# A change to a kernel

A Trainium2 kernel in raw Bass. Each change is traced through the code before it is run; then its result is given, and at the end why.

## The inputs

From the reference program:

~~~python
kernel_name = 'mk_macaron_d1_jaxref_r8_098fc4'
~~~

The reference program's inputs, by name, type and shape:

~~~text
L0_attn_x: float32 [1, 2048, 128]
L0_attn_W_qkv: float32 [384, 128]
L0_attn_b_qkv: float32 [384]
L0_ffn_group_centroids: float32 [8, 128]
L0_ffn_expert_centroids: float32 [32, 128]
L0_ffn_bias: float32 [32]
L0_ffn_wg: float32 [32, 128, 256]
L0_ffn_wu: float32 [32, 128, 256]
L0_ffn_wd: float32 [32, 256, 128]
L0_ffn_sg: float32 [128, 256]
L0_ffn_su: float32 [128, 256]
L0_ffn_sd: float32 [256, 128]
~~~

## The kernel

This version passes the check below. Parts that the changes do not touch are left out, as marked.

~~~python
from contextlib import ExitStack
import numpy as np
import concourse.bass as bass
from concourse import mybir
F32 = mybir.dt.float32
U32 = mybir.dt.uint32
ALU = mybir.AluOpType
ACT = mybir.ActivationFunctionType
AX = mybir.AxisListType
P = 128
D = 128
TOKENS = 2048
TILES = TOKENS // P
GT = 4
GROUPS = TILES // GT
GW = GT * P
E = 32
NG = 8
EPG = E // NG
K = 4
H = 256
HC = H // P
CAP = max(1, int(TOKENS / E * K * 1.25))
# ... lines 24 to 26 left out
SLOTS = E * CAP
FAR = 1 << 16
ROW = D + 2
# ... lines 30 to 35 left out
FILLS = 8
XB = 8
WB = 4
C_IDENT, C_TRI, C_STRICT, C_ONES, C_BLOCK = (i * P for i in range(5))
# ... lines 40 to 58 left out
    for at, t in ((C_COS, cos), (C_SIN, sin)):
# ... lines 60 to 62 left out
def macaron(nc, x, consts, places, wqkv, bqkv, cents, ebias, ew, sgu, sd, out):
    x_t = x.rearrange("(t p) d -> p t d", p=P)
    out_t = out.rearrange("(t p) d -> p t d", p=P)
    with ExitStack() as ctx:
        def sb(name, shape, dt=F32):
            return ctx.enter_context(nc.sbuf_tensor(name, shape, dt))
        def sem(name):
            return ctx.enter_context(nc.semaphore(name))
        slots = [nc.dram_tensor(f"slots{f}", [SLOTS, ROW], F32, kind="Internal").ap() for f in range(2)]
        routed = [nc.dram_tensor(f"routed{f}", [TOKENS * K, D], F32, kind="Internal").ap() for f in range(2)]
        bank = [ctx.enter_context(nc.psum_tensor(f"bank{i}", [P, 512], F32)) for i in range(8)]
        cst = sb("cst", [P, C_ALL])
        plc = sb("plc", [P, TILES * K], U32)
        w_qkv = sb("w_qkv", [P, 3 * D])
        b_qkv = sb("b_qkv", [P, 3 * D])
        cen = sb("cen", [NG + E, D])
        cen_sq = sb("cen_sq", [NG + E, D])
        cen_n = sb("cen_n", [NG + E, 4])
        cenT = sb("cenT", [P, P])
# ... lines 82 to 99 stand in the diff
        es = sb("es", [P, GT, E])
        g8 = sb("g8", [P, GT, 8])
        gi8 = sb("gi8", [P, GT, 8], U32)
        gif = sb("gif", [P, GT, K])
        geq = sb("geq", [P, GT * K, NG])
        gm = sb("gm", [P, GT, NG])
        pen = sb("pen", [P, GT, NG])
# ... lines 107 to 121 left out
        seen = sb("seen", [P, GT + 1, E])
        pe_ = sb("pe_", [P, GT * K, E])
# ... lines 124 to 131 stand in the diff
        eg = sb("eg", [P, HC, CAP])
        eh = [sb(f"eh{b}", [P, HC, CAP]) for b in range(2)]
        eo = [sb(f"eo{b}", [P, ST, D]) for b in range(2)]
        yk = sb("yk", [P, GROUPS * GT * K * D])
# ... lines 136 to 148 left out
        ident = cst[:, C_IDENT:C_IDENT + P]
        tri = cst[:, C_TRI:C_TRI + P]
        strict = cst[:, C_STRICT:C_STRICT + P]
        ones = cst[:, C_ONES:C_ONES + P]
# ... lines 153 to 176 stand in the diff
            return ap.unsqueeze(axis).to_broadcast(shape)
        def expert(f, i, d):
# ... lines 179 to 200 stand in the diff
                nc.vector.tensor_scalar(ve[kind][:], mv[kind][:, :, 1], LN_EPS, None, ALU.add).then_inc(S[f"var_eps_{kind}"], 1)
                dve.wait_ge(S[f"var_eps_{kind}"], n + 1)
                nc.vector.reciprocal(sq[kind][:, 0, :], ve[kind][:]).then_inc(S[f"var_inv_{kind}"], 1)
                dve.wait_ge(S[f"var_inv_{kind}"], n + 1)
# ... lines 205 to 231 stand in the diff
                    i = nc.vector.max(g8[:, j, :], sc[:, j, 0:NG])
                i.then_inc(S["g_top"], 1)
                dve.wait_ge(S["g_top"], q + 1)
                dve.sem_inc(passed["dve"], 1)
                for j in range(GT):
                    i = nc.vector.max_index(gi8[:, j, :], g8[:, j, :], sc[:, j, 0:NG])
                i.then_inc(S["g_idx"], 1)
                dve.wait_ge(S["g_idx"], q + 1)
                nc.vector.tensor_copy(gif[:], gi8[:, :, 0:K]).then_inc(S["g_idxf"], 1)
                dve.wait_ge(S["g_idxf"], q + 1)
                nc.vector.tensor_tensor(geq[:], bc(gif[:].rearrange("p j k -> p (j k)"), 2, NG),
                                        bc(iota[:, 0:NG], 1, GT * K), ALU.is_equal).then_inc(S["g_eq"], 1)
                dve.wait_ge(S["g_eq"], q + 1)
                nc.vector.tensor_reduce(gm[:], geq[:].rearrange("p (j k) g -> p j g k", k=K), AX.X,
                                        ALU.add).then_inc(S["g_mask"], 1)
                dve.wait_ge(S["g_mask"], q + 1)
                nc.vector.tensor_scalar(pen[:], gm[:], 1e9, -1e9, ALU.mult, ALU.add).then_inc(S["g_pen"], 1)
                dve.wait_ge(S["es_ready"], q + 1)
                nc.vector.tensor_tensor(mk0[:], es[:].rearrange("p j (g e) -> p (j g) e", e=EPG),
                                        bc(gm[:].rearrange("p j g -> p (j g)"), 2, EPG), ALU.mult).then_inc(S["mk_half"], 1)
                dve.wait_ge(S["mk_half"], q + 1)
                dve.wait_ge(S["g_pen"], q + 1)
                nc.vector.tensor_tensor(mk[:], mk0[:], bc(pen[:].rearrange("p j g -> p (j g)"), 2, EPG),
                                        ALU.add).then_inc(S["mk_ready"], 1)
                dve.wait_ge(S["mk_ready"], q + 1)
                dve.sem_inc(passed["dve"], 1)
                mkj = mk[:].rearrange("p (j g) e -> p j (g e)", j=GT)
                for j in range(GT):
                    i = nc.vector.max(v8[:, j, :], mkj[:, j, :])
                i.then_inc(S["v_top"], 1)
                dve.wait_ge(S["v_top"], q + 1)
                dve.sem_inc(passed["dve"], 1)
                for j in range(GT):
                    i = nc.vector.max_index(vi8[:, j, :], v8[:, j, :], mkj[:, j, :])
                i.then_inc(S["v_idx"], 1)
                nc.vector.tensor_tensor(dlt[:], v8[:, :, 0:K], v8[:, :, 0:1].to_broadcast([P, GT, K]),
                                        ALU.subtract).then_inc(S["delta"], 1)
            def route_counts(q):
# ... lines 270 to 272 left out
                nc.vector.tensor_tensor(oh[:], bc(eif[:].rearrange("p j k -> p (j k)"), 2, E),
                                        bc(iota, 1, GT * K), ALU.is_equal).then_inc(S["hot"], 1)
                dve.wait_ge(S["hot"], q + 1)
                nc.vector.tensor_reduce(cnt[:], oh[:].rearrange("p (j k) e -> p j e k", k=K), AX.X,
                                        ALU.add).then_inc(S["count"], 1)
                dve.wait_ge(S["count"], q + 1)
                dve.wait_ge(S["seen_ready"], (GT + 1) * q + AHEAD)
                for j in range(GT):
# ... lines 281 to 291 stand in the diff
                dve.wait_ge(S["e_den"], q + 1)
                nc.vector.reciprocal(rden[:], den[:]).then_inc(S["e_rden"], 1)
                dve.wait_ge(S["e_num"], q + 1)
                dve.wait_ge(S["e_rden"], q + 1)
                nc.vector.tensor_tensor(ex[:], num[:], rden[:], ALU.mult).then_inc(S["e_exp"], 1)
                dve.wait_ge(S["e_exp"], q + 1)
                nc.vector.tensor_reduce(sm[:], ex[:], AX.X, ALU.add).then_inc(S["e_sum"], 1)
                dve.wait_ge(S["e_sum"], q + 1)
                nc.vector.reciprocal(rsm[:], sm[:]).then_inc(S["e_rsum"], 1)
                dve.wait_ge(S["prefix_out"], q + 1)
                nc.vector.tensor_tensor(
                    pe_[:].rearrange("p (j k) e -> p j k e", k=K), oh[:].rearrange("p (j k) e -> p j k e", k=K),
                    bc(bank[6][:, 0:GT * E].rearrange("p (j e) -> p j e", j=GT), 2, K),
                    ALU.mult).then_inc(S["pos_part"], 1)
                dve.wait_ge(S["pos_part"], q + 1)
                nc.vector.tensor_copy(seen[:, 0, :], seen[:, GT, :]).then_inc(S["seen_ready"], 1)
                nc.vector.tensor_reduce(pos[:], pe_[:], AX.X, ALU.add).then_inc(S["pos_ready"], 1)
                dve.wait_ge(S["pos_ready"], q + 1)
                nc.vector.tensor_scalar(far[:], pos[:], float(CAP), float(FAR), ALU.is_ge, ALU.mult).then_inc(S["far_ready"], 1)
                nc.vector.scalar_tensor_tensor(out=slot0[:], in0=eif[:].rearrange("p j k -> p (j k)"), scalar=float(CAP),
# ... lines 312 to 343 stand in the diff
                        e = E * f + 2 * i + b
                        dve.wait_ge(S["e_gate_act"], e + 1)
                        dve.wait_ge(S["e_up_out"], e + 1)
                        for c in range(HC):
                            m = nc.vector.tensor_tensor(eh[b][:, c, :], eg[:, c, :], bank[3 + c][:, 0:CAP], ALU.mult)
# ... lines 349 to 356 stand in the diff
                dve.wait_ge(S["y_sum"], n + 1)
                dve.wait_ge(S["base_ready"], GROUPS * (f + 1) + AHEAD)
                xr = xres_of(g)
                nc.vector.tensor_tensor(xr, xr, y1[:], ALU.add).then_inc(S["x1_ready"], 1)
# ... lines 361 to 366 left out
                nc.vector.tensor_tensor(qkv[b][:], bank[1][:, 0:3 * D], b_qkv[:], ALU.add).then_inc(S["qkv_biased"], 1)
# ... lines 368 to 403 left out
            def attention(g, j, behind, ahead):
# ... lines 405 to 418 left out
                if j == 0:
                    if ahead:
                        dve.wait_ge(S["x1_ready"], g + 2)
                        dve.sem_inc(passed["dve"], 1)
                        norm_stats("a", g + 1, g + 1)
# ... lines 424 to 430 stand in the diff
                        apply_f(q, g - 1)
# ... lines 432 to 449 stand in the diff
            nc.vector.memset(zeros[:], 0.0).then_inc(S["empty_set"], 1)
            nc.vector.memset(seen[:], 0.0).then_inc(S["empty_set"], 1)
            nc.vector.memset(state[:], 0.0).then_inc(S["empty_set"], 1)
            nc.vector.memset(cenT[:], 0.0).then_inc(S["empty_set"], 1)
# ... lines 454 to 460 stand in the diff
            dve.wait_ge(S["cen_root"], 1)
            nc.vector.tensor_scalar(cen_n[:, 2:3], cen_n[:, 1:2], 1e-12, None, ALU.max).then_inc(S["cen_inv0"], 1)
            dve.wait_ge(S["cen_inv0"], 1)
            nc.vector.reciprocal(cen_n[:, 3:4], cen_n[:, 2:3]).then_inc(S["cen_inv"], 1)
            dve.wait_ge(S["cen_inv"], 1)
            nc.vector.tensor_scalar(cen_sq[:], cen[:], cen_n[:, 3:4], None, ALU.mult).then_inc(S["cen_scaled"], 1)
            dve.wait_ge(S["cen_turned"], 1)
            nc.vector.tensor_copy(cenT[:, 0:NG + E], bank[2][:, 0:NG + E]).then_inc(S["cenT_ready"], 1)
# ... lines 469 to 476 stand in the diff
            dve.wait_ge(S["empty_set"], 9)
            combine(0, 0)
            dve.wait_ge(S["x1_ready"], 1)
            norm_stats("a", 0, 0)
# ... lines 481 to 486 left out
            with dve.Fori(1, GROUPS - 1) as g:
                for j in range(GT):
                    attention(g, j, True, True)
            for j in range(GT):
# ... lines 491 to 499 stand in the diff
            def roots(kind, n):
# ... lines 501 to 530 stand in the diff
                nc.scalar.activation(vp[b][:].rearrange("p (h x) -> p h x", h=HEADS)[:, :, 0:DH],
                                     qkv[b][:, 2 * D:].rearrange("p (h e) -> p h e", h=HEADS),
                                     ACT.Copy).then_inc(S["vp_ready"], 1)
            def attention(g, j, behind, ahead):
                q = g + (GROUPS - 1)
                t = GT * g + j
                if is_tile(g, j + 1):
                    act.wait_ge(S["qk_turned"], t + 2)
                    nc.scalar.activation(qkT[(j + 1) % 2][:], bank[2][:, 0:2 * P], ACT.Copy).then_inc(S["qkT_ready"], 1)
                    spread_values(g, j + 1)
                if j == 0:
                    if ahead:
                        roots("a", g + 1)
                    if behind:
                        roots("f", q)
                if j == 1:
                    if ahead:
# ... lines 548 to 560 stand in the diff
                act.wait_ge(S["e_up_out"], e - 1 if d else E * f)
                nc.scalar.activation(xbT[d % 2][:], bank[0][:, 0:CAP], ACT.Copy).then_inc(S["xT_ready"], 1)
# ... lines 563 to 577 left out
            def experts(f):
# ... lines 579 to 586 left out
                with act.Fori(0, E // XB - 1) as i:
# ... lines 588 to 592 left out
            for name in ("xfT_ready_a", "xfT_ready_f", "qkT_ready", "e_scaled", "rows_x", "oT_ready"):
# ... lines 594 to 601 stand in the diff
            attention(0, -1, False, False)
            for j in range(GT):
                attention(0, j, False, True)
            with act.Fori(1, GROUPS - 1) as g:
                for j in range(GT):
# ... lines 607 to 656 stand in the diff
                pe.wait_ge(S["xT_ready"], e)
                for t, m in enumerate(SIZES):
                    a = nc.tensor.transpose(bank[0][:, t * P:t * P + m], xb[d % XB][0:m, t, 0:D], ident[0:m, 0:m])
# ... lines 660 to 717 left out
            def attention(g, j, behind, ahead):
# ... lines 719 to 726 left out
                    nc.tensor.transpose(bank[2][:, P:2 * P], qk[b][:, D:], ident).then_inc(S["qk_turned"], 1)
# ... lines 728 to 736 left out
                if after:
                    pe.wait_ge(S["qkT_ready"], t + 2 + AHEAD)
                    nc.tensor.matmul(bank[2][:, 0:D], qk[b][:, D:], qkv[b][:, 2 * D:], start=True,
# ... lines 740 to 742 left out
                if j == 1:
# ... lines 744 to 750 stand in the diff
                    if j == 2 and behind:
                        pe.wait_ge(S["scores_n"], q + 1)
                    pe.wait_ge(S["oT_ready"], t + AHEAD)
                    pe.wait_ge(S["x2_ready"], t - 1 + AHEAD)
                    nc.tensor.transpose(bank[6][:, 0:D], oT[:], ident).then_inc(S["attn_out"], 1)
# ... lines 756 to 759 left out
                    weigh_values(g, j, 2)
# ... lines 761 to 771 stand in the diff
                    weigh_values(g, j, 3)
# ... lines 773 to 779 stand in the diff
            pe.wait_ge(S["empty_set"], 8)
            pe.wait_ge(S["cen_scaled"], 1)
# ... lines 782 to 789 stand in the diff
            turn("a", 0)
# ... lines 791 to 794 left out
            with pe.Fori(1, GROUPS - 1) as g:
                for j in range(GT):
                    attention(g, j, True, True)
# ... lines 798 to 819 stand in the diff
                for t, m in enumerate(SIZES):
                    pool.indirect_dma_start(
                        routed[f], bass.IndirectOffsetOnAxis(ap=xb[d][:].bitcast(U32)[0:m, t, D + 1:D + 2], axis=0),
                        eo[d % 2][0:m, t, :], None, bounds_check=last_place, oob_is_err=False).then_inc(s_sc[d], 16)
                if not (f == 0 and isinstance(i, int) and d == 0):
# ... lines 825 to 836 stand in the diff
            with pool.Fori(1, E // XB) as i:
                for d in range(XB):
# ... lines 839 to 845 stand in the diff
            with pool.Fori(1, E // XB) as i:
# ... lines 847 to 849 left out
        def _(sp):
            def load_weights(b, e):
                sp.dma_start(w_e[b][:], ew[bass.ds(e, 1), :, :].rearrange("e p n -> (e p) n")).then_inc(s_w[b], 16)
            def load_slots(f, b, e):
                src = slots[f]
                sp.dma_start(xb[b][:, 0:FULL, :], src[bass.ds(e * CAP, FULL * P), :].rearrange("(t p) r -> p t r", p=P)
# ... lines 856 to 866 stand in the diff
            sp.dma_start(xres[:].rearrange("p (t d) -> p t d", t=TILES), x_t).then_inc(S["x_in"], 16)
            sp.dma_start(w_sgu[:], sgu).then_inc(S["small_in"], 16)
            sp.dma_start(w_sd[:].rearrange("p (c d) -> p c d", c=HC), sd.rearrange("(c p) d -> p c d", p=P)).then_inc(S["small_in"], 16)
            sp.dma_start(w_qkv[:], wqkv).then_inc(S["small_in"], 16)
            sp.dma_start(b_qkv[:], bqkv.to_broadcast([P, 3 * D])).then_inc(S["small_in"], 16)
            sp.dma_start(e_bias[:], ebias.to_broadcast([P, E])).then_inc(S["small_in"], 16)
            sp.wait_ge(S["empty_set"], 8)
            for c in range(FILLS):
                fill_slots(0, c)
            for f in range(2):
                if f == 0:
                    sp.wait_ge(S["slot_ready"], 2)
                    for c in range(FILLS):
# ... lines 880 to 886 stand in the diff
                    for c in range(2):
                        fill_slots(1, c)
                        fill_routed(1, c)
                with sp.Fori(0, E // XB - 1) as i:
                    for d in range(XB):
                        sp.wait_ge(S["e_down"], expert(f, i, d) + 1)
                        sp.sem_inc(passed["sp"], 1)
                        load_weights(d % WB, expert(0, i, d) + WB)
                        sp.wait_ge(s_sc[d], sent_count(f, i, d))
                        sp.sem_inc(passed["sp"], 1)
# ... lines 897 to 901 left out
                for d in range(XB - WB):
                    sp.wait_ge(S["e_down"], E * f + E - XB + d + 1)
# ... lines 904 to 915 stand in the diff
                        sp.sem_inc(passed["sp"], 1)
                        sp.dma_start(out_t[:, bass.ds(g * GT, GT), :], xres_of(g)).then_inc(S["out_sent"], 16)
            sp.wait_ge(S["out_sent"], 16 * GROUPS)
# ... lines 919 to 944 left out
~~~

## The check

Each version is built for the chip and then run in the instruction-level simulator with its race detector on. The run must end, and the outputs must be finite and agree with the reference within bounds. A version can fail by a data race, a semaphore race, a deadlock, NaN or inf, wrong values, a read of memory that it has not written, or a refusal by the build. The simulator fills memory that was never written with NaN and refuses most reads of bytes that still belong to an earlier tile.

## Change 1, to the kernel above

~~~diff
--- before.py
+++ after.py
@@ -82,18 +82,19 @@
         e_bias = sb("e_bias", [P, E])
         w_sgu = sb("w_sgu", [P, 2 * H])
         w_sd = sb("w_sd", [P, HC * D])
-        zeros = sb("zeros", [P, 8 * D])
-        empty = sb("empty", [P, 10 * ROW])
+        zeros = sb("zeros", [P, D])
+        empty = sb("empty", [P, ROW])
         xres = sb("xres", [P, TILES * D])
-        st = {k: sb(f"st_{k}", [P, GT, 6]) for k in "af"}
-        mv = {k: sb(f"mv_{k}", [P, GT, 2]) for k in "af"}
-        ve = {k: sb(f"ve_{k}", [P, GT]) for k in "af"}
-        sq = {k: sb(f"sq_{k}", [P, 2, GT]) for k in "af"}
-        rs = {k: sb(f"rs_{k}", [P, 2, GT]) for k in "af"}
+        span = {"a": GT, "f": GT, "i": TILES}
+        st = {k: sb(f"st_{k}", [P, n, 6]) for k, n in span.items()}
+        mv = {k: sb(f"mv_{k}", [P, n, 2]) for k, n in span.items()}
+        ve = {k: sb(f"ve_{k}", [P, n]) for k, n in span.items()}
+        sq = {k: sb(f"sq_{k}", [P, 2, n]) for k, n in span.items()}
+        rs = {k: sb(f"rs_{k}", [P, 2, n]) for k, n in span.items()}
         xf = {k: sb(f"xf_{k}", [P, GT, D]) for k in "af"}
         xfT = {k: sb(f"xfT_{k}", [P, GW]) for k in "af"}
-        rn0 = sb("rn0", [P, GT])
-        rn = sb("rn", [P, GT])
+        rn0 = {k: sb(f"rn0_{k}", [P, span[k]]) for k in "fi"}
+        rn = {k: sb(f"rn_{k}", [P, span[k]]) for k in "fi"}
         gs = sb("gs", [P, HC, GW])
         hs = sb("hs", [P, HC, GW])
         sc = sb("sc", [P, GT, NG + E])
@@ -124,8 +125,8 @@
         pos = sb("pos", [P, GT * K])
         far = sb("far", [P, GT * K])
         slot0 = sb("slot0", [P, GT * K])
-        slot = sb("slot", [P, GT * K], U32)
-        rows = sb("rows", [P, GT, K, ROW])
+        slot = [sb(f"slot_index{b}", [P, GT * K], U32) for b in range(2)]
+        rows0 = sb("rows0", [P, GT, K, ROW])
         w_e = [sb(f"w_e{b}", [P, 3 * H]) for b in range(WB)]
         xb = [sb(f"xb{b}", [P, ST, ROW]) for b in range(XB)]
         xbT = [sb(f"xbT{b}", [P, CAP]) for b in range(2)]
@@ -153,24 +154,30 @@
         block_mask = cst[:, C_BLOCK:C_BLOCK + P]
         head_mask = cst[:, C_HEAD:C_HEAD + HB]
         iota = cst[:, C_IOTA:C_IOTA + E]
-        names = """consts_in small_in x_in empty_set empty_sent0 zeros_sent0 slots_sent routed_sent
+        names = """consts_in small_in x_in empty_set empty_sent0 zeros_sent0
             empty_sent1 zeros_sent1 cen_in cen_square cen_root cen_inv0 cen_inv cen_scaled cen_turned cenT_ready
             stats_a mean_var_a var_eps_a var_inv_a sq_ready_a roots_a xf_ready_a xf_turned_a xfT_ready_a
+            stats_i mean_var_i var_eps_i var_inv_i sq_ready_i roots_i xf_ready_i xf_turned_i xfT_ready_i
+            norm_floor_i norm_inv_i norm_floor_f norm_inv_f
             stats_f mean_var_f var_eps_f var_inv_f sq_ready_f roots_f xf_ready_f xf_turned_f xfT_ready_f
-            norm_floor norm_inv router_out gates_up vp_ready state_read oT_out oT_ready shared_gate shared_hidden shared_out base_ready
+            router_out gates_up vp_ready state_read oT_out oT_ready shared_gate shared_hidden shared_out base_ready
             scores_n es_ready g_top g_idx g_idxf g_eq g_mask g_pen mk_half mk_ready v_top v_idx v_idxf
             delta tanh_ready e_num e_den e_rden e_exp e_sum e_rsum hot count seen_ready prefix_out
             rows_free results_free pos_part pos_ready far_ready slot_half slot_ready rows_x rows_gate
             x_turned xT_ready e_gate_out e_up_out e_gate_act e_hidden e_down e_scaled
-            yk_in y_pairs y_sum x1_ready qkv_out qkv_biased rope_parts rope_ready qk_turned qkT_ready
+            y_pairs y_sum x1_ready qkv_out qkv_biased rope_parts rope_ready qk_turned qkT_ready
             qx_ready score_out masked attn_out kv_out x2_ready kv_masked state_ready out_sent""".split()
         S = {n: sem(n) for n in names}
         passed = {e: sem(f"passed_{e}") for e in ("dve", "pool", "sp")}
         AHEAD = 1
         s_w = [sem(f"weights_in{b}") for b in range(WB)]
         s_xb = [sem(f"slots_in{b}") for b in range(XB)]
+        s_rows = [sem(f"slots_sent{b}") for b in range(2)]
+        s_yk = [sem(f"yk_in{g}") for g in range(GROUPS)]
         s_sc = [sem(f"results_sent{b}") for b in range(XB)]
         block = ctx.enter_context(nc.Block())
+        def sent_before(kind, q):
+            return q + (2 if kind == "f" else 1) * AHEAD
         def bc(ap, axis, n):
             shape = list(ap.shape)
             shape.insert(axis, n)
@@ -179,22 +186,34 @@
             return XB * i + (E * f + d)
         def sent_count(f, i, d):
             return (i + (E // XB * f + d // XB + 1)) * (16 * ST)
+        def normed(kind, g):
+            return (yk[:, bass.ds(g * GW, GW)].rearrange("p (j d) -> p j d", j=GT) if kind == "i" else xf[kind][:])
+        def turned(kind, g):
+            return yk[:, bass.ds(g * GW + TILES * D, GW)] if kind == "i" else xfT[kind][:]
+        def rows_of(b):
+            at = 2 * TILES * D
+            return (yk[:, at:at + GT * K * ROW].rearrange("p (j k r) -> p j k r", j=GT, k=K) if b else rows0[:])
+        def gates_of(kind, c):
+            return bank[2 + c if kind == "i" else 7]
+        def ups_of(kind, c):
+            return bank[4 + c if kind == "i" else 0]
+        def out_of(kind):
+            return bank[0 if kind == "i" else 7]
         def xres_of(g):
             return xres[:, bass.ds(g * GW, GW)].rearrange("p (j d) -> p j d", j=GT)
-        def ln_pass(f, g, second=True):
-            return g if f == 0 else GROUPS + 2 * g + (1 if second else 0)
         def is_tile(g, j):
             return not isinstance(g, int) or 0 <= GT * g + j < TILES
         @block.vector
         def _(dve):
             def norm_stats(kind, n, g):
-                xr = xres_of(g)
-                for j in range(GT):
+                tiles = span[kind]
+                xr = xres[:, bass.ds(g * GW, tiles * D)].rearrange("p (j d) -> p j d", j=tiles)
+                for j in range(tiles):
                     i = nc.vector.bn_stats(st[kind][:, j, :], xr[:, j, :])
                 i.then_inc(S[f"stats_{kind}"], 1)
                 dve.wait_ge(S[f"stats_{kind}"], n + 1)
                 dve.sem_inc(passed["dve"], 1)
-                for j in range(GT):
+                for j in range(tiles):
                     i = nc.vector.bn_aggr(mv[kind][:, j, :], st[kind][:, j, :])
                 i.then_inc(S[f"mean_var_{kind}"], 1)
                 dve.wait_ge(S[f"mean_var_{kind}"], n + 1)
@@ -205,27 +224,34 @@
                 nc.vector.scalar_tensor_tensor(out=sq[kind][:, 1, :], in0=mv[kind][:, :, 1], scalar=float(D),
                                                in1=sq[kind][:, 0, :], op0=ALU.mult,
                                                op1=ALU.mult).then_inc(S[f"sq_ready_{kind}"], 1)
-            def norm_apply(kind, n, g):
+            def norm_apply(kind, n, g, at=0):
                 xr = xres_of(g)
                 dve.wait_ge(S[f"roots_{kind}"], n + 1)
                 for j in range(GT):
-                    nc.vector.tensor_scalar(xf[kind][:, j, :], xr[:, j, :], mv[kind][:, j, 0:1], rs[kind][:, 0, j:j + 1],
+                    nc.vector.tensor_scalar(normed(kind, g)[:, j, :], xr[:, j, :], mv[kind][:, at + j, 0:1],
+                                            rs[kind][:, 0, at + j:at + j + 1],
                                             ALU.subtract, ALU.mult).then_inc(S[f"xf_ready_{kind}"], 1)
+            def norm_lengths(kind, n):
+                nc.vector.tensor_scalar(rn0[kind][:], rs[kind][:, 1, :], 1e-12, None, ALU.max).then_inc(S[f"norm_floor_{kind}"], 1)
+                dve.wait_ge(S[f"norm_floor_{kind}"], n + 1)
+                nc.vector.reciprocal(rn[kind][:], rn0[kind][:]).then_inc(S[f"norm_inv_{kind}"], 1)
             def apply_f(q, g):
-                dve.wait_ge(S["xf_turned_f"], q + AHEAD)
+                dve.wait_ge(S["xf_turned_f"], q - GROUPS + AHEAD)
                 dve.wait_ge(S["rows_x"], q + AHEAD)
-                norm_apply("f", q, g)
-                nc.vector.tensor_scalar(rn0[:], rs["f"][:, 1, :], 1e-12, None, ALU.max).then_inc(S["norm_floor"], 1)
-                dve.wait_ge(S["norm_floor"], q + 1)
-                nc.vector.reciprocal(rn[:], rn0[:]).then_inc(S["norm_inv"], 1)
+                norm_apply("f", q - GROUPS, g)
+                norm_lengths("f", q - GROUPS)
             def apply_a(g):
                 dve.wait_ge(S["xf_turned_a"], g + AHEAD)
                 norm_apply("a", g, g)
-            def route_experts(q):
-                dve.wait_ge(S["norm_inv"], q + 1)
+            def route_experts(kind, q, g):
+                if kind == "f":
+                    dve.wait_ge(S["norm_inv_f"], q - GROUPS + 1)
+                    lengths = rn["f"][:]
+                else:
+                    lengths = rn["i"][:, bass.ds(g * GT, GT)]
                 dve.wait_ge(S["router_out"], q + 1)
                 nc.vector.tensor_tensor(sc[:], bank[6][:].rearrange("p (j e) -> p j e", j=GT)[:, :, 0:NG + E],
-                                        bc(rn[:], 2, NG + E), ALU.mult).then_inc(S["scores_n"], 1)
+                                        bc(lengths, 2, NG + E), ALU.mult).then_inc(S["scores_n"], 1)
                 dve.wait_ge(S["scores_n"], q + 1)
                 nc.vector.tensor_tensor(es[:], sc[:, :, NG:], bc(e_bias[:], 1, GT), ALU.add).then_inc(S["es_ready"], 1)
                 for j in range(GT):
@@ -281,11 +307,12 @@
                     nc.vector.tensor_tensor(seen[:, j + 1, :], seen[:, j, :], cnt[:, j, :],
                                             ALU.add).then_inc(S["seen_ready"], 1)
                     dve.wait_ge(S["seen_ready"], (GT + 1) * q + j + 1 + AHEAD)
-            def shared_hidden(q, c):
+            def shared_hidden(kind, q, c):
                 dve.wait_ge(S["gates_up"], HC * q + c + 1 + AHEAD)
                 dve.wait_ge(S["shared_gate"], HC * q + c + 1)
-                nc.vector.tensor_tensor(hs[:, c, :], gs[:, c, :], bank[0][:], ALU.mult).then_inc(S["shared_hidden"], 1)
-            def route_slots(q, g):
+                nc.vector.tensor_tensor(hs[:, c, :], gs[:, c, :], ups_of(kind, c)[:], ALU.mult).then_inc(S["shared_hidden"], 1)
+            def route_slots(kind, q, g, b):
+                rows = rows_of(b)
                 dve.wait_ge(S["tanh_ready"], q + 1)
                 nc.vector.tensor_scalar(num[:], th[:], 1.0, None, ALU.add).then_inc(S["e_num"], 1)
                 nc.vector.tensor_scalar(den[:], th[:], -1.0, 1.0, ALU.mult, ALU.add).then_inc(S["e_den"], 1)
@@ -312,32 +339,28 @@
                                                in1=pos[:], op0=ALU.mult, op1=ALU.add).then_inc(S["slot_half"], 1)
                 dve.wait_ge(S["far_ready"], q + 1)
                 dve.wait_ge(S["slot_half"], q + 1)
-                dve.wait_ge(S["rows_free"], q + AHEAD)
-                nc.vector.tensor_tensor(slot[:], slot0[:], far[:], ALU.add).then_inc(S["slot_ready"], 1)
+                dve.wait_ge(S["rows_free"], sent_before(kind, q))
+                nc.vector.tensor_tensor(slot[b][:], slot0[:], far[:], ALU.add).then_inc(S["slot_ready"], 1)
                 dve.wait_ge(S["e_rsum"], q + 1)
                 nc.vector.scalar_tensor_tensor(out=rows[:, :, :, D], in0=ex[:], scalar=0.5,
                                                    in1=rsm[:].unsqueeze(2).to_broadcast([P, GT, K]),
                                                    op0=ALU.mult, op1=ALU.mult)
-                nc.vector.tensor_copy(rows[:].bitcast(U32)[:, :, :, D + 1],
+                nc.vector.tensor_copy(rows.bitcast(U32)[:, :, :, D + 1],
                                       plc[:, bass.ds(g * (GT * K), GT * K)].rearrange("p (j k) -> p j k", j=GT)
                                       ).then_inc(S["rows_gate"], 1)
-            def shared_out(q, g):
+            def shared_out(kind, q, g):
                 dve.wait_ge(S["shared_out"], q + 1)
                 xr = xres_of(g)
-                nc.vector.scalar_tensor_tensor(out=xr.rearrange("p j d -> p (j d)"), in0=bank[7][:], scalar=0.5,
+                nc.vector.scalar_tensor_tensor(out=xr.rearrange("p j d -> p (j d)"), in0=out_of(kind)[:], scalar=0.5,
                                                in1=xr.rearrange("p j d -> p (j d)"), op0=ALU.mult,
                                                op1=ALU.add).then_inc(S["base_ready"], 1)
-            def feed_forward(q, g):
-                dve.wait_ge(S["base_ready"], q + AHEAD)
-                dve.sem_inc(passed["dve"], 1)
-                norm_stats("f", q, g)
-                apply_f(q, g)
-                route_experts(q)
+            def feed_forward(kind, q, g, b):
+                route_experts(kind, q, g)
                 route_counts(q)
-                shared_hidden(q, 0)
-                shared_hidden(q, 1)
-                route_slots(q, g)
-                shared_out(q, g)
+                route_slots(kind, q, g, b)
+                shared_hidden(kind, q, 0)
+                shared_hidden(kind, q, 1)
+                shared_out(kind, q, g)
             def experts(f):
                 with dve.Fori(0, E // 2) as i:
                     for b in range(2):
@@ -349,8 +372,8 @@
                         m.then_inc(S["e_hidden"], 1)
             def combine(f, g):
                 n = GROUPS * f + g
-                dve.wait_ge(S["yk_in"], 16 * (n + 1))
-                y = yk[:, bass.ds(g * (GW * K), GW * K)].rearrange("p (j k) -> p j k", j=GT)
+                dve.wait_ge(s_yk[g], 16 * (f + 1))
+                y = yk[:, g * GW * K:(g + 1) * GW * K].rearrange("p (j k) -> p j k", j=GT)
                 nc.vector.tensor_tensor(y2[:], y[:, :, 0:2 * D], y[:, :, 2 * D:], ALU.add).then_inc(S["y_pairs"], 1)
                 dve.wait_ge(S["y_pairs"], n + 1)
                 nc.vector.tensor_tensor(y1[:], y2[:, :, 0:D], y2[:, :, D:], ALU.add).then_inc(S["y_sum"], 1)
@@ -424,7 +447,7 @@
                     if behind:
                         dve.wait_ge(S["x2_ready"], GT * g + AHEAD)
                         dve.sem_inc(passed["dve"], 1)
-                        norm_stats("f", q, g - 1)
+                        norm_stats("f", q - GROUPS, g - 1)
                     if ahead:
                         apply_a(g + 1)
                     if behind:
@@ -432,18 +455,19 @@
                 if j in (1, 2) and not behind:
                     combine(0, j + 1)
                 if j == 1 and behind:
-                    route_experts(q)
+                    route_experts("f", q, g - 1)
                 if j == 2 and behind:
                     route_counts(q)
-                    shared_hidden(q, 0)
                 if j == 3 and behind:
-                    shared_hidden(q, 1)
-                    route_slots(q, g - 1)
+                    shared_hidden("f", q, 1)
+                    route_slots("f", q, g - 1, 0)
                 if is_tile(g, j + 1):
                     mask(g, j + 1, 2)
                     mask(g, j + 1, 3)
+                if j == 2 and behind:
+                    shared_hidden("f", q, 0)
                 if j == 3 and behind:
-                    shared_out(q, g - 1)
+                    shared_out("f", q, g - 1)
             for name in ("shared_hidden", "qkv_biased", "kv_masked", "masked", "x2_ready", "state_ready", "seen_ready", "base_ready"):
                 dve.sem_inc(S[name], AHEAD)
             nc.vector.memset(empty[:], 0.0).then_inc(S["empty_set"], 1)
@@ -454,7 +478,7 @@
             for b in range(2):
                 nc.vector.memset(vp[b][:], 0.0).then_inc(S["empty_set"], 1)
             dve.wait_ge(S["empty_set"], 7)
-            nc.vector.memset(empty[:].bitcast(U32).rearrange("p (n r) -> p n r", r=ROW)[:, :, D + 1], FAR).then_inc(S["empty_set"], 1)
+            nc.vector.memset(empty[:].bitcast(U32)[:, D + 1:D + 2], FAR).then_inc(S["empty_set"], 1)
             dve.wait_ge(S["cen_in"], 16)
             nc.vector.tensor_tensor_reduce(cen_sq[:], cen[:], cen[:], 1.0, 0.0, ALU.mult, ALU.add,
                                            cen_n[:, 0:1]).then_inc(S["cen_square"], 1)
@@ -469,8 +493,15 @@
             dve.wait_ge(S["consts_in"], 32)
             dve.wait_ge(S["small_in"], 16 * 5)
             dve.wait_ge(S["x_in"], 16)
-            with dve.Fori(0, GROUPS) as g:
-                feed_forward(g, g)
+            norm_stats("i", 0, 0)
+            for g in range(GROUPS):
+                norm_apply("i", 0, g, g * GT)
+                if g == 0:
+                    norm_lengths("i", 0)
+            dve.wait_ge(S["norm_inv_i"], 1)
+            with dve.Fori(0, GROUPS // 2) as h:
+                for b in range(2):
+                    feed_forward("i", 2 * h + b, 2 * h + b, b)
             experts(0)
             dve.wait_ge(S["seen_ready"], (GT + 1) * GROUPS + AHEAD)
             nc.vector.memset(seen[:, 0, :], 0.0).then_inc(S["empty_set"], 1)
@@ -491,9 +522,11 @@
                 attention(GROUPS - 1, j, True, False)
             attention(GROUPS - 1, GT, False, False)
             dve.wait_ge(S["x2_ready"], TILES + AHEAD)
-            feed_forward(2 * GROUPS - 1, GROUPS - 1)
+            norm_stats("f", GROUPS - 1, GROUPS - 1)
+            apply_f(2 * GROUPS - 1, GROUPS - 1)
+            feed_forward("f", 2 * GROUPS - 1, GROUPS - 1, 0)
             experts(1)
-            with dve.Fori(0, GROUPS) as g:
+            for g in range(GROUPS):
                 combine(1, g)
         @block.scalar
         def _(act):
@@ -501,30 +534,24 @@
                 act.wait_ge(S[f"sq_ready_{kind}"], n + 1)
                 nc.scalar.activation(rs[kind][:], sq[kind][:], ACT.Sqrt).then_inc(S[f"roots_{kind}"], 1)
             def turn_f(q):
-                act.wait_ge(S["xf_turned_f"], q + 1 + AHEAD)
+                act.wait_ge(S["xf_turned_f"], q - GROUPS + 1 + AHEAD)
                 act.wait_ge(S["gates_up"], HC * q + AHEAD)
                 nc.scalar.activation(xfT["f"][:], bank[7][:], ACT.Copy).then_inc(S["xfT_ready_f"], 1)
             def turn_a(g):
                 act.wait_ge(S["xf_turned_a"], g + 1 + AHEAD)
                 act.wait_ge(S["qkv_out"], GT * g + AHEAD)
                 nc.scalar.activation(xfT["a"][:], bank[0][:], ACT.Copy).then_inc(S["xfT_ready_a"], 1)
-            def shared_gate(q, c):
+            def shared_gate(kind, q, c):
                 act.wait_ge(S["gates_up"], HC * q + c + 1 + AHEAD)
                 act.wait_ge(S["shared_hidden"], HC * q + AHEAD)
-                nc.scalar.activation(gs[:, c, :], bank[7][:], ACT.Silu).then_inc(S["shared_gate"], 1)
-            def fill_rows(q):
+                nc.scalar.activation(gs[:, c, :], gates_of(kind, c)[:], ACT.Silu).then_inc(S["shared_gate"], 1)
+            def fill_rows(kind, q, g, b):
                 act.wait_ge(S["delta"], q + 1)
                 nc.scalar.activation(th[:], dlt[:], ACT.Tanh, scale=0.5).then_inc(S["tanh_ready"], 1)
-                act.wait_ge(S["rows_free"], q + AHEAD)
-                for j in range(GT):
-                    i = nc.scalar.activation(rows[:, j, :, 0:D], bc(xf["f"][:, j, :], 1, K), ACT.Copy)
+                act.wait_ge(S["rows_free"], sent_before(kind, q))
+                for j in range(GT):
+                    i = nc.scalar.activation(rows_of(b)[:, j, :, 0:D], bc(normed(kind, g)[:, j, :], 1, K), ACT.Copy)
                 i.then_inc(S["rows_x"], 1)
-            def feed_forward(q):
-                roots("f", q)
-                turn_f(q)
-                shared_gate(q, 0)
-                shared_gate(q, 1)
-                fill_rows(q)
             def spread_values(g, j):
                 act.wait_ge(S["qkv_biased"], GT * g + j + 1 + AHEAD)
                 b = j % 2
@@ -548,13 +575,13 @@
                         turn_a(g + 1)
                     if behind:
                         turn_f(q)
+                if j in (2, 3) and behind:
+                    shared_gate("f", q, j - 2)
                 if is_tile(g, j):
                     act.wait_ge(S["oT_out"], t + 1)
                     nc.scalar.activation(oT[:], bank[3][:, 0:P], ACT.Copy).then_inc(S["oT_ready"], 1)
-                if j in (2, 3) and behind:
-                    shared_gate(q, j - 2)
                 if j == 3 and behind:
-                    fill_rows(q)
+                    fill_rows("f", q, g - 1, 0)
             def turn_x(f, i, d):
                 e = expert(f, i, d)
                 act.wait_ge(S["x_turned"], e + 1)
@@ -594,8 +621,16 @@
                 act.sem_inc(S[name], AHEAD)
             act.wait_ge(S["cen_square"], 1)
             nc.scalar.activation(cen_n[:, 1:2], cen_n[:, 0:1], ACT.Sqrt).then_inc(S["cen_root"], 1)
-            with act.Fori(0, GROUPS) as g:
-                feed_forward(g)
+            roots("i", 0)
+            for g in range(GROUPS):
+                act.wait_ge(S["xf_turned_i"], g + 1)
+                nc.scalar.activation(turned("i", g), bank[1][:] if g % 2 else bank[0][:], ACT.Copy).then_inc(S["xfT_ready_i"], 1)
+            with act.Fori(0, GROUPS // 2) as h:
+                for b in range(2):
+                    q = 2 * h + b
+                    shared_gate("i", q, 0)
+                    shared_gate("i", q, 1)
+                    fill_rows("i", q, q, b)
             experts(0)
             roots("a", 0)
             turn_a(0)
@@ -607,50 +642,52 @@
                     attention(g, j, True, True)
             for j in range(GT):
                 attention(GROUPS - 1, j, True, False)
-            feed_forward(2 * GROUPS - 1)
+            last = 2 * GROUPS - 1
+            roots("f", GROUPS - 1)
+            turn_f(last)
+            shared_gate("f", last, 0)
+            fill_rows("f", last, GROUPS - 1, 0)
+            shared_gate("f", last, 1)
             experts(1)
         @block.tensor
         def _(pe):
             def turn(kind, n):
-                to = bank[0 if kind == "a" else 7]
+                to = {"a": bank[0], "f": bank[7], "i": bank[n % 2] if kind == "i" else None}[kind]
                 if kind == "f":
-                    pe.wait_ge(S["base_ready"], n + AHEAD)
+                    pe.wait_ge(S["base_ready"], n + GROUPS + AHEAD)
                 for j in range(GT):
                     pe.wait_ge(S[f"xf_ready_{kind}"], GT * n + j + 1)
-                    i = nc.tensor.transpose(to[:, j * P:(j + 1) * P], xf[kind][:, j, :], ident)
+                    i = nc.tensor.transpose(to[:, j * P:(j + 1) * P], normed(kind, n)[:, j, :], ident)
                 i.then_inc(S[f"xf_turned_{kind}"], 1)
-            def router(q):
-                pe.wait_ge(S["xfT_ready_f"], q + 1 + AHEAD)
-                for j in range(GT):
-                    i = nc.tensor.matmul(bank[6][:, j * P:(j + 1) * P], xfT["f"][:, j * P:(j + 1) * P], cenT[:],
+            def router(kind, q, g):
+                if kind == "f":
+                    pe.wait_ge(S["xfT_ready_f"], q - GROUPS + 1 + AHEAD)
+                for j in range(GT):
+                    i = nc.tensor.matmul(bank[6][:, j * P:(j + 1) * P], turned(kind, g)[:, j * P:(j + 1) * P], cenT[:],
                                          start=True, stop=True)
                 i.then_inc(S["router_out"], 1)
-            def gate_up_shared(q, c):
-                if c:
+            def gate_up_shared(kind, q, g, c):
+                if c and kind == "f":
                     pe.wait_ge(S["shared_gate"], HC * q + c)
                     pe.wait_ge(S["shared_hidden"], HC * q + c + AHEAD)
-                nc.tensor.matmul(bank[7][:], w_sgu[:, c * P:(c + 1) * P], xfT["f"][:], start=True, stop=True)
-                nc.tensor.matmul(bank[0][:], w_sgu[:, H + c * P:H + (c + 1) * P], xfT["f"][:], start=True,
+                xT = turned(kind, g)
+                nc.tensor.matmul(gates_of(kind, c)[:], w_sgu[:, c * P:(c + 1) * P], xT, start=True, stop=True)
+                nc.tensor.matmul(ups_of(kind, c)[:], w_sgu[:, H + c * P:H + (c + 1) * P], xT, start=True,
                                  stop=True).then_inc(S["gates_up"], 1)
             def prefix(q):
                 pe.wait_ge(S["seen_ready"], (GT + 1) * q + GT + AHEAD)
                 nc.tensor.matmul(bank[6][:, 0:GT * E], strict, cnt[:].rearrange("p j e -> p (j e)"), start=True, stop=False)
                 nc.tensor.matmul(bank[6][:, 0:GT * E], ones, seen[:, 0:GT, :].rearrange("p j e -> p (j e)"),
                                  start=False, stop=True).then_inc(S["prefix_out"], 1)
-            def down_shared(q):
+            def down_shared(kind, q):
+                if kind == "i":
+                    pe.wait_ge(S["base_ready"], q + AHEAD)
                 pe.wait_ge(S["shared_hidden"], HC * (q + 1) + AHEAD)
                 for j in range(GT):
                     for c in range(HC):
-                        i = nc.tensor.matmul(bank[7][:, j * D:(j + 1) * D], hs[:, c, j * P:(j + 1) * P],
+                        i = nc.tensor.matmul(out_of(kind)[:, j * D:(j + 1) * D], hs[:, c, j * P:(j + 1) * P],
                                              w_sd[:, c * D:(c + 1) * D], start=(c == 0), stop=(c == HC - 1))
                 i.then_inc(S["shared_out"], 1)
-            def feed_forward(q):
-                turn("f", q)
-                router(q)
-                gate_up_shared(q, 0)
-                gate_up_shared(q, 1)
-                prefix(q)
-                down_shared(q)
             def turn_x(f, i, d):
                 e = expert(f, i, d)
                 pe.wait_ge(s_xb[d % XB], (i + (E // XB * f + d // XB + 1)) * 32)
@@ -744,7 +781,7 @@
                     if ahead:
                         turn("a", g + 1)
                     if behind:
-                        turn("f", q)
+                        turn("f", q - GROUPS)
                 if is_tile(g, j - 1):
                     if j % GT == 0:
                         pe.wait_ge(S["pos_part"], q + j // GT)
@@ -761,11 +798,11 @@
                 if behind and j in (1, 3):
                     pe.wait_ge(S["x2_ready"], t + AHEAD)
                 if behind and j == 1:
-                    router(q)
+                    router("f", q, g - 1)
                 if behind and j == 3:
                     prefix(q)
                 if behind and j >= 2:
-                    gate_up_shared(q, j - 2)
+                    gate_up_shared("f", q, g - 1, j - 2)
                 if after:
                     scores(g, j + 1, 2)
                 if now:
@@ -773,7 +810,7 @@
                 if after:
                     scores(g, j + 1, 3)
                 if behind and j == 3:
-                    down_shared(q)
+                    down_shared("f", q)
             for name in ("xf_turned_a", "xf_turned_f", "gates_up", "qkv_out"):
                 pe.sem_inc(S[name], AHEAD)
             pe.wait_ge(S["consts_in"], 32)
@@ -782,8 +819,17 @@
             nc.tensor.transpose(bank[2][:, 0:NG + E], cen_sq[:], ident[0:NG + E, 0:NG + E]).then_inc(S["cen_turned"], 1)
             pe.wait_ge(S["cenT_ready"], 1)
             pe.wait_ge(S["small_in"], 16 * 5)
-            with pe.Fori(0, GROUPS) as g:
-                feed_forward(g)
+            for g in range(GROUPS):
+                if g >= 2:
+                    pe.wait_ge(S["xfT_ready_i"], g - 1)
+                turn("i", g)
+            pe.wait_ge(S["xfT_ready_i"], GROUPS)
+            for g in range(GROUPS):
+                router("i", g, g)
+                gate_up_shared("i", g, g, 0)
+                gate_up_shared("i", g, g, 1)
+                prefix(g)
+                down_shared("i", g)
             pe.wait_ge(S["base_ready"], GROUPS + AHEAD)
             experts(0)
             pe.wait_ge(S["e_scaled"], E + AHEAD)
@@ -798,22 +844,27 @@
             for j in range(GT):
                 attention(GROUPS - 1, j, True, False)
             attention(GROUPS - 1, GT, False, False)
-            feed_forward(2 * GROUPS - 1)
+            last = 2 * GROUPS - 1
+            turn("f", GROUPS - 1)
+            router("f", last, GROUPS - 1)
+            gate_up_shared("f", last, GROUPS - 1, 0)
+            prefix(last)
+            gate_up_shared("f", last, GROUPS - 1, 1)
+            down_shared("f", last)
             pe.wait_ge(S["base_ready"], 2 * GROUPS + AHEAD)
             experts(1)
         @block.gpsimd
         def _(pool):
-            def dispatch(f, q):
+            def dispatch(f, q, b):
+                rows = rows_of(b)
                 pool.wait_ge(S["rows_gate"], q + 1)
                 pool.wait_ge(S["rows_x"], q + 1 + AHEAD)
                 pool.sem_inc(passed["pool"], 1)
                 for j in range(GT):
                     for k in range(K):
                         pool.indirect_dma_start(
-                            slots[f], bass.IndirectOffsetOnAxis(ap=slot[:, j * K + k:j * K + k + 1], axis=0),
-                            rows[:, j, k, :], None, bounds_check=last_slot, oob_is_err=False).then_inc(S["slots_sent"], 16)
-                pool.wait_ge(S["slots_sent"], (q + 1) * (16 * GT * K))
-                pool.sem_inc(S["rows_free"], 1)
+                            slots[f], bass.IndirectOffsetOnAxis(ap=slot[b][:, j * K + k:j * K + k + 1], axis=0),
+                            rows[:, j, k, :], None, bounds_check=last_slot, oob_is_err=False).then_inc(s_rows[b], 16)
             def results(f, i, d):
                 pool.wait_ge(S["e_scaled"], expert(f, i, d) + 1 + AHEAD)
                 pool.sem_inc(passed["pool"], 1)
@@ -825,12 +876,15 @@
                     pool.wait_ge(s_sc[(d - 1) % XB], sent_count(f, i, d - 1))
                     pool.sem_inc(S["results_free"], 1)
             for name in ("rows_free", "results_free"):
-                pool.sem_inc(S[name], AHEAD * (2 if name == "results_free" else 1))
+                pool.sem_inc(S[name], 2 * AHEAD)
             last_slot = pool.to_reg(SLOTS - 1)
             last_place = pool.to_reg(TOKENS * K - 1)
             pool.wait_ge(S["empty_sent0"], 16 * 8)
-            with pool.Fori(0, GROUPS) as g:
-                dispatch(0, g)
+            with pool.Fori(0, GROUPS // 2) as h:
+                for b in range(2):
+                    dispatch(0, 2 * h + b, b)
+                    pool.wait_ge(s_rows[b], (h + 1) * (16 * GT * K))
+                    pool.sem_inc(S["rows_free"], 1)
             pool.wait_ge(S["zeros_sent0"], 16 * 8)
             for d in range(XB):
                 results(0, 0, d)
@@ -839,7 +893,9 @@
                     results(0, i, d)
             pool.wait_ge(S["empty_sent1"], 16 * 8)
             with pool.Fori(0, GROUPS) as g:
-                dispatch(1, GROUPS + g)
+                dispatch(1, GROUPS + g, 0)
+                pool.wait_ge(s_rows[0], (g + (GROUPS // 2 + 1)) * (16 * GT * K))
+                pool.sem_inc(S["rows_free"], 1)
             pool.wait_ge(S["zeros_sent1"], 16 * 8)
             for d in range(XB):
                 results(1, 0, d)
@@ -856,11 +912,11 @@
                              ).then_inc(s_xb[b], 16)
                 sp.dma_start(xb[b][0:REST, FULL, :], src[bass.ds(e * CAP + FULL * P, REST), :]).then_inc(s_xb[b], 16)
             def fill_slots(f, c):
-                a = slots[f].rearrange("(p n) r -> p (n r)", n=10)
-                sp.dma_start(a[bass.ds(c * P, P), :], empty[:]).then_inc(S[f"empty_sent{f}"], 16)
+                a = slots[f].rearrange("(p n) r -> p n r", n=SLOTS // (P * FILLS))
+                sp.dma_start(a[bass.ds(c * P, P), :, :], bc(empty[:], 1, SLOTS // (P * FILLS))).then_inc(S[f"empty_sent{f}"], 16)
             def fill_routed(f, c):
-                z = routed[f].rearrange("(p n) d -> p (n d)", n=8)
-                sp.dma_start(z[bass.ds(c * P, P), :], zeros[:]).then_inc(S[f"zeros_sent{f}"], 16)
+                z = routed[f].rearrange("(p n) d -> p n d", n=TOKENS * K // (P * FILLS))
+                sp.dma_start(z[bass.ds(c * P, P), :, :], bc(zeros[:], 1, TOKENS * K // (P * FILLS))).then_inc(S[f"zeros_sent{f}"], 16)
             sp.dma_start(cen[:], cents).then_inc(S["cen_in"], 16)
             sp.dma_start(cst[:], consts).then_inc(S["consts_in"], 16)
             sp.dma_start(plc[:], places).then_inc(S["consts_in"], 16)
@@ -880,7 +936,8 @@
                         fill_routed(0, c)
                 for d in range(WB):
                     load_weights(d, d)
-                sp.wait_ge(S["slots_sent"], 16 * K * TILES * (f + 1))
+                sp.wait_ge(s_rows[0], 16 * K * GT * (GROUPS // 2 + GROUPS * f))
+                sp.wait_ge(s_rows[1], 16 * K * GT * (GROUPS // 2))
                 for d in range(XB):
                     load_slots(f, d, d)
                 if f == 0:
@@ -904,12 +961,10 @@
                     load_weights(d % WB, E - WB + d)
                 for d in range(XB):
                     sp.wait_ge(s_sc[d], 16 * ST * (E // XB) * (f + 1))
-                with sp.Fori(0, GROUPS) as g:
-                    sp.dma_start(yk[:, bass.ds(g * (GW * K), GW * K)].rearrange("p (j x) -> p j x", j=GT),
-                                 routed[f][bass.ds(g * (GW * K), GW * K), :].rearrange("(j p k) d -> p j (k d)", p=P, k=K)
-                                 ).then_inc(S["yk_in"], 16)
-                    sp.wait_ge(S["yk_in"], 16 * (g + (GROUPS * f + 1)))
-                    sp.sem_inc(passed["sp"], 1)
+                for g in range(GROUPS):
+                    sp.dma_start(yk[:, g * GW * K:(g + 1) * GW * K].rearrange("p (j x) -> p j x", j=GT),
+                                 routed[f][g * GW * K:(g + 1) * GW * K, :].rearrange("(j p k) d -> p j (k d)", p=P, k=K)
+                                 ).then_inc(s_yk[g], 16)
                 if f:
                     with sp.Fori(0, GROUPS) as g:
                         sp.wait_ge(S["x1_ready"], g + (GROUPS + 1))
~~~

### Trace

1. The diff, hunk by hunk.
   - Buffers: `zeros` and `empty` shrink to one row. LayerNorm state gains kind `"i"` with 16 tiles. `rn0`/`rn` become dicts. `slot` becomes two tensors, `rows` becomes `rows0`.
   - Semaphores: the `_i` set, `norm_*_i/f`, `s_rows[2]`, `s_yk[4]` and `sent_before` are added. `slots_sent`, `yk_in`, `norm_floor` and `norm_inv` go.
   - Helpers: `normed`, `turned` and `rows_of(1)` alias `yk`. `gates_of`, `ups_of` and `out_of` give banks 2/3, 4/5 and 0 for `"i"`.
   - DVE: one 16-tile norm, `route_slots` before `shared_hidden`, `f` counts offset by GROUPS, static `combine`, and `shared_hidden(…,0)` after the masks.
   - ACT: `"i"` copies, `shared_gate` before the `oT` copy, and a new tail order.
   - PE: `turn("i")` on banks 0/1, unrolled first phase, new tail.
   - Pool and SP: two row buffers, broadcast fills, per-group `yk` loads.

2. Fill DMAs. SLOTS = 32*320 = 10240, and 10240/(128*8) = 10. The destination is [128,10,130] and the source `bc(empty[:],1,10)` is [128,10,130] with step 0. `routed`: 8192/1024 = 8, both sides [128,8,128]. The Trainium skill (DMA page) allows a source to repeat and forbids only a repeating destination. Column 129 is set to FAR after `empty_set` 7, and SP waits for 8. The bytes match the old 10-row image.

3. Does the overlay fit in `yk`? Width is 4*4*4*128 = 8192. `normed` uses 0..2047, `turned` 2048..4095, and `rows_of(1)` 4096..4096+2080 = 6175. They are disjoint and inside. The first DMA into `yk` follows SP's waits on `s_rows[0]`, `s_rows[1]`, `e_down` and `s_sc`. The row DMAs are covered by `s_rows`. ACT's reads of `normed` precede `rows_x`, which dispatch awaits. PE's reads of `turned` precede its experts, hence `e_down`. Closed.

4. Sixteen-tile norm. `xres[:, ds(0, 2048)]` views as 16 tiles. `mean_var_i`, `sq_ready_i` and `roots_i` all go to 1 and are awaited at n+1 = 1. `norm_apply("i",0,g,g*GT)` uses columns 4g..4g+3 of `mv` and `rs`. `xf_ready_i` climbs to 16; PE waits 4n+j+1, with 16 the last. `rn["i"]` is ready at `norm_inv_i` 1, awaited before the loop, and is sliced at 4g.

5. Banks 0/1 in `turn("i")`. g=0 writes bank 0 and g=1 bank 1. g=2 waits `xfT_ready_i` ≥ 1 and g=3 waits ≥ 2, so ACT's copy out of the reused bank has ended. Neither `xf_turned_i` nor `xfT_ready_i` is in a printed AHEAD list, and their waits carry no AHEAD: consistent. PE waits 4 before the routers.

6. First-phase banks for q=1.
   - Bank 6: is `router(1)` free to overwrite while DVE reads the prefix of q=0? `down_shared(0)` waits `shared_hidden` ≥ 2+1. DVE issues those after `route_slots(0)`, which waited `pos_part` ≥ 1. Closed.
   - Banks 2..5: the same wait follows both ups reads, and each hidden waited its `shared_gate`, so ACT's reads are over.
   - Bank 0: `down_shared(1)` waits `base_ready` ≥ 2, i.e. DVE's read for q=0 is done. At q=0 the AHEAD credit passes, and step 5 covers ACT.
   - Bank 2 also held the centroid transpose; `cenT_ready` closes that.
   - `gs` waits `shared_hidden` 2q+1. `hs` is rewritten after DVE waited `shared_out` q. `cnt` and `seen` are rewritten after `prefix_out`.

7. Does the first phase deadlock? PE: router, both gate pairs without waits, prefix on `seen_ready` 5q+5, down. ACT: gates, then `delta` and tanh. DVE: scores, counts, slots (needs tanh, prefix), hidden, out. ACT's gates need PE's pairs for q and hidden from q-1. No cycle for q=0 or q=3.

8. Row buffers. `rows_free` starts at 2. For `"i"`, the wait q+1 demands q-1 dispatches complete: q=2 demands dispatch 0, whose buffer it reuses; q=3 demands dispatch 1. For `"f"`, q+2 demands q complete: q=4 needs all four, q=7 all seven. Pool waits `s_rows[b]` ≥ (h+1)*256, reaching 512 on each. In the second phase it waits (g+3)*256, giving 768..1536. SP waits 512 and 512 for f=0, then 64*4*(2+4)/1 in units 16*4*4 = 256: 6*256 = 1536. Each set is fully awaited before the next on its semaphore, so the DMA page's warning about two in-flight DMAs filling one count does not bite. `slot[b]` and both writers of `rows_of(b)` sit behind the same wait.

9. `f` counts. At g=1, q=4, so n=0. `xf_turned_f` ≥ 0+1 passes by credit. `turn("f",0)` waits `xf_ready_f` 1..4 and `base_ready` ≥ 5. `xfT_ready_f` is awaited at 2 by the router with one credit. `norm_inv_f` ≥ 1. The last pass has n=3: 16, 8, 5 and 4 respectively. Counters not offset (`rows_x`, `gates_up`, `shared_gate`, `shared_hidden`) still include the first four groups.

10. Moved order inside attention. At j=2 PE issues `gate_up_shared(…,0)` without waits, before the following scores. ACT's earlier `shared_gate` therefore needs nothing behind its own `oT` copy. DVE's hidden 0 now follows masks for tile 3, whose scores PE issues in j=2. At j=3 PE waits for hidden 0 before pair 1: only j=2 work is needed. The printed `oT_ready` wait there is t+AHEAD, i.e. tile j-1, which ACT copied in trip j=2. ACT's gate 1 ahead of `oT` for tile 3 is therefore not needed by that PE prefix. The bodies of `mask` and part of DVE attention are left out; no printed wait forms a cycle. Bank 0 is next overwritten by pair 1, after hidden 0.

11. Tail, q=7. PE: turn, router, pair 0, prefix, pair 1 (waits `shared_gate` 15, `shared_hidden` 16), down. ACT: gate 0, rows, gate 1. DVE: slots, hidden 0, hidden 1. Slots need tanh and prefix, both before pair 1. Hidden 0 releases pair 1, and then gate 1 and hidden 1 follow. No cycle.

12. `yk` loads. The four loads use separate semaphores, with waits 16 and then 32. For f=1, SP first waits every second-round `s_sc`, which lies behind DVE's second expert phase, and so behind all first-round `combine` reads. Printed `combine` calls use Python integers; the call for group 1 is in left-out lines and would be static, since attention's uses are.

13. Removed waits. DVE's `base_ready` wait at the head of `feed_forward` guarded stats reads. Groups touch disjoint `xres` columns, and the first `shared_out` write follows PE transposes fed by all `xf_ready_i`. `combine` still waits `base_ready` for all four. Names: every new semaphore is in `names`; the total is near 150. Any hidden use of `rows` or `slot` would be in left-out lines.

14. The forecast is a pass. The riskiest new access is `router("i", q)` overwriting bank 6 with no wait of its own; `down_shared`'s wait on `shared_hidden` behind DVE's `pos_part` wait closes it. Next is `yk` serving as scratch, closed by `s_rows` and `e_down`. Residual doubt lies with the left-out attention lines and the register-addressed broadcast views.

Verdict before the run: it passes the check (chance of passing: 83 in 100).

### Result

The version deadlocked.

~~~text
DeadlockException: Deadlock detected!
simulate(): machine quiescent with 12 timeline(s) still parked — deadlock:
  Core 0: DVE waits for ACT, ACT waits for DVE.
  The program has branches, so an instruction said to be still to come may never run.
  Core 0: DVE is stuck at I-824 (TensorScalarPtr, kernel.py:231): roots_f (Sem143) is 0 and must be >= 1. ACT I-1923 (Activation, kernel.py:535) would add 1, but ACT is stuck at it; 2 more instructions would add to it.
  Core 0: ACT is stuck at I-1923 (Activation, kernel.py:535): sq_ready_f (Sem142) is 1 and must be >= 5. DVE I-812 (TensorScalarPtr, kernel.py:224) adds 1 on each pass of its loop, and DVE is stuck in that loop at I-824; 2 more instructions would add to it.
  Core 0: SP is stuck at I-4712 (EventSemaphore, just before kernel.py:911): slots_sent0 (Se
~~~

## Trying a fix

DVE I-824 is the subtract-and-scale of `norm_apply`, held until `roots_f` reaches 1. ACT I-1923 is the Sqrt in `roots`, held until `sq_ready_f` reaches 5 while it stands at 1. In `attention` at g=1, q = 1 + 3 = 4. The change makes DVE call `norm_stats("f", q - GROUPS, g - 1)`, so kind `"f"` now counts from zero, but ACT still calls `roots("f", q)` and demands q + 1 = 5. Only one statistics pass has run, and DVE cannot run another before this root. The SP line is cut after `slots_sent0`; likely it follows from the missing dispatches. The call has to use the same n as DVE; shifting it there, as `turn_f` and the tail's `roots("f", GROUPS - 1)` already are, leaves the other printed counts right.

~~~diff
--- before.py
+++ after.py
@@ -570,5 +570,5 @@
                         roots("a", g + 1)
                     if behind:
-                        roots("f", q)
+                        roots("f", q - GROUPS)
                 if j == 1:
                     if ahead:
~~~

At g=1, 2 and 3 the root now waits for `sq_ready_f` at 1, 2 and 3, and the tail for 4, one for each pass of DVE. `roots_f` then meets each `norm_apply`. No buffer or semaphore is added. The remaining risk is a fault behind this deadlock: the moved `shared_hidden` and `shared_gate` calls in attention pass left-out lines, and the second dispatch and `yk` loads have not yet run. Their printed counts agree, so a pass is likely. Chance of passing: 85 in 100.

The patched version passed the check.

The run confirms that the one-line offset cures the deadlock; the patched version was not run on a chip. It adds no order and gives up no overlap or part of the change. The printed code shows no other place to mend. One clause of the forecast is too wide: that the "`yk` loads have not yet run" holds for the second round only, since `combine(0, 0)`, ahead of attention, waits on `s_yk[0]`.

## Why change 1 failed

A wait for at least a count can end only if the increments still to come can be delivered without the instructions behind it on the engine that it holds up. In this code each engine computes the counts that it waits for from its own pass number, so each count has to be one that the increments on that semaphore, credits included, can reach by then.

Before the change the first phase called `norm_stats("f", g, g)` for its four groups. Those increments came ahead of attention, so the next one met the wait of ACT's call with q.

A chip would hang too (not run); the Trainium skill's page on debugging hangs names unsatisfiable semaphore waits as a usual cause.

The trace in hindsight. Step 9 missed the fault. It recounted `f` waits of DVE and PE, but none of ACT's, and never the pair `sq_ready_f` and `roots_f` in attention. The kernel text prints ACT's `if behind:` / `roots("f", q)`, no hunk of the change alters it, and `q = g + (GROUPS - 1)` is printed as well. The tail's `roots("f", GROUPS - 1)` beside the untouched attention call showed the new convention.

Step 10's "no printed wait forms a cycle" is therefore false, since it looked only at j = 2 and 3 and skipped the j = 0 norm. Step 11's tail is consistent in itself but is never reached in the failing version. Step 13's "every new semaphore is in `names`" is false, since `s_rows` and `s_yk` are made outside that list; the failure does not turn on it. Step 3's sum is off by one: 4096 + 2080 is 6176, and 6175 is the last column used, so its claim that the three parts fit stands. Step 14's pass falls with step 9, and its doubts about left-out lines pointed away from a printed one. The patched version, which differs in that one call, passed.

To carry over. When a change alters which increments a semaphore gets or where its count starts, list every wait on that semaphore on every engine, including calls the diff leaves untouched, and compare the count that each asks for, from its first trip on, with the increments that can come before it.
